# A change to a kernel

A Trainium2 kernel in raw Bass. Each change is traced through the code before it is run; then its result is given, and at the end why.

## The inputs

The reference program's inputs, by name, type and shape:

~~~text
L0_attn_hidden: float32 [16, 256, 128]
L0_attn_W_ctrl: float32 [128, 864]
L0_attn_b_ctrl: float32 [864]
L0_attn_W_block: float32 [64, 2, 2]
L0_attn_qconv_w: float32 [128, 4]
L0_attn_kconv_w: float32 [128, 4]
L0_attn_vconv_w: float32 [128, 4]
L0_attn_rms_m_w: float32 [8]
L0_attn_rms_v_w: float32 [128]
L0_attn_W_out: float32 [256, 128]
L0_attn_b_out: float32 [128]
L0_ffn_w_gate: float32 [352, 128]
L0_ffn_w_up: float32 [352, 128]
L0_ffn_w_down: float32 [128, 352]
~~~

## The kernel

This version passes the check below. Parts that the changes do not touch are left out, as marked.

~~~python
import concourse.bass as bass
from concourse import mybir
from contextlib import ExitStack
NB, NT, D = 16, 256, 128
NH, HD = 16, 8
F = 352
TAPS = 4
CT = 32
EARLY = 10
NC = NT // CT
NM = CT // 2
NTOK = NB * CT
NG = NTOK // 128
# ... lines 14 to 20 left out
def build(nc, hidden, wcols, bcols, conv_rows, conv_cols, wblk, wffn_gate, wffn_up, wffn_down,
          wout, rmsm_col, rmsv_col, b_og, b_out, out, zscr, abscr, rscr):
    fp32, i32 = mybir.dt.float32, mybir.dt.int32
    ALU, ACT, AX = mybir.AluOpType, mybir.ActivationFunctionType, mybir.AxisListType
    MUL, ADD, SUB = ALU.mult, ALU.add, ALU.subtract
    with ExitStack() as ctx:
        def sb(name, shape):
            return ctx.enter_context(nc.sbuf_tensor(name, shape, fp32))
# ... lines 29 to 34 left out
        ident = sb("ident", [128, 128])
        ones_row = sb("ones_row", [1, 128])
        ones_col = sb("ones_col", [128, 1])
        eps = sb("eps", [128, 4])
        w_all = sb("w_all", [128, 928])
        W_UG, W_ANG, W_CAND, W_Q, W_AB, W_OG = 0, 128, 256, 384, 768, 800
# ... lines 41 to 55 left out
        NWQ = 6 * 128 + F
        HID = [sb(f"HID{p}", [128, NG * F]) for p in range(2)]
        HM = sb("HM", [128, NG * F])
        wq_src = HID[1][:, 0:NWQ]
        PQ = sb("PQ", [128, 2, NM, 128])
# ... lines 61 to 65 left out
        w_gu = sb("w_gu", [128, 2, F])
        w_dn = sb("w_dn", [128, 3, 128])
        X = sb("X", [128, NG, 128])
        XR = sb("XR", [128, NG, 128])
        XN = [sb(f"XN{p}", [128, NG, 128]) for p in range(2)]
# ... lines 71 to 76 left out
        SG = [sb(f"SG{i}", [128, F]) for i in range(2)]
        h_s = sb("h_s", [128, 4, NG * F // QB])
        HQT = [sb(f"HQT{i}", [128, 3, 128]) for i in range(2)]
        GT = [sb(f"GT{p}", [128, 512]) for p in range(2)]
        GL = sb("GL", [128, 512])
        GG = sb("GG", [128, 512])
        V2, SM = sb("V2", [128, 512]), sb("SM", [128, 512])
        v_s = sb("v_s", [128, 2, NG])
        XNT = [sb(f"XNT{p}", [128, NB, CT]) for p in range(2)]
        Z = sb("Z", [128, NZ, NTOK])
        AB = sb("AB", [32, NTOK])
        CAND, UPD, RET = sb("CAND", [128, 512]), sb("UPD", [128, 512]), sb("RET", [128, 512])
        YA, YN = sb("YA", [128, 512]), sb("YN", [128, 512])
        OC = sb("OC", [128, 2, NTOK])
        VSQ = V2
# ... lines 92 to 98 stand in the diff
        BC = [sb(f"BC{p}", [128, 2, 2, NM]) for p in range(2)]
        GA = [sb(f"GA{p}", [128, 2, NM]) for p in range(2)]
        A1B0 = sb("A1B0", [128, 2, NM])
        T1, T2 = sb("T1", [128, LO, NM]), sb("T2", [128, LO, NM])
        KH = [sb(f"KH{p}", [128, NM, 2, LO]) for p in range(2)]
        S = sb("S", [128, 2 * NM + 1, 2, HD, HD])
        MP = sb("MP", [128, 2, LO, HD])
        PD = sb("PD", [128, 2, 2, HD])
        DT = [sb(f"DT{p}", [128, NM, 2, LO]) for p in range(2)]
        OP = sb("OP", [128, 2, 128])
        OS = sb("OS", [128, 128])
        VP = sb("VP", [128, LO, 3])
# ... lines 111 to 117 stand in the diff
        XT_B, GATE_B, UP_B, HT_B, M_B, V_B = (bank(n) for n in ("XT_B", "GATE_B", "UP_B", "HT_B", "M_B", "V_B"))
# ... lines 119 to 124 stand in the diff
        x_in, xr_in, z_st, ro_st, oc_in, out_st = (sem(n) for n in (
            "x_loaded", "residual_loaded", "z_stored", "reads_stored", "outs_loaded", "out_stored"))
        lb_qkv, lb_in = two("relaid_qkv_loaded"), two("relaid_rest_loaded")
        ab_in, ab_st = two("alpha_beta_loaded"), sem("alpha_beta_stored")
        zq_st, vo_st, ov_in = sem("z_qkv_stored"), sem("vec_stored"), sem("vec_outs_loaded")
        names = ("ln_stats ln_aggr ln_std ln_rstd xn_ready pj_done pj_evac f_evac n_ready f_ready sc_ready "
                 "rc_done sq_ready ss_ready st_ready ri_ready prepb cq_ready reads_early prod pred delta outer osum state gs "
                 "vprod vec reads rd_red r_odd rsq rms_sum rms_sd rms_inv vsq fin_m fin_v vsd vinv v2 sm outsum out_ready "
                 "qxd qxp xq_tr xqt gu sg hmul qhd qhp ht_tr ht dn gl gg og gt").split()
        s = {n: sem(n) for n in names}
        block = ctx.enter_context(nc.Block())
        def num(ch):
            return 2 * ch[0] + ch[1]
        def move(ch, d):
            return ch[0] + (ch[1] + d) // 2, (ch[1] + d) % 2
        def past(value):
            return not isinstance(value, int) or value > 0
        def counts(eng, *values):
            return [x if isinstance(x, int) else eng.snap(eng.to_reg(x)) for x in values]
        def steps_of(eng, ch):
            start = num(ch) * CT if isinstance(ch[0], int) else (num(ch) * CT) % NT
            return bass.ds(start if isinstance(start, int) else eng.snap(eng.to_reg(start), min_val=0, max_val=NT - CT), CT)
        def run_chunks(eng, before, body, after):
# ... lines 148 to 150 left out
            with eng.Fori(1, NC // 2 - 1) as i:
                body((i, 0), None)
                body((i, 1), None)
            for c in (NC - 2, NC - 1):
                body((c // 2, c % 2), c)
            after()
        def has(c, d):
            return c is None or 0 <= c + d < NC
# ... lines 159 to 175 left out
        def heads(ap):
            return ap.rearrange("q (h i) m -> q h i m", i=HD)
        def coef(ap):
            return bcast(ap, 2, HD)
        def prepb_norm(eng, tt, ch):
# ... lines 181 to 185 left out
            if past(NM * (c - 1)):
                eng.wait_ge(s["state"], NM * (c - 1))
            if past(6 * (c - 2) + 4):
                eng.wait_ge(s["reads"], 6 * (c - 2) + 4)
            lb = LB[p][:, :, 0:2, :].rearrange("q (h i) n t -> q h i (n t)", i=HD)
            tt(QK[p][:, :, :, :].rearrange("q (h i) n t -> q h i (n t)", i=HD), lb,
                            bcast(sr[:, :, :], 2, HD), MUL).then_inc(s["prepb"], 1)
# ... lines 193 to 198 left out
        def prepb_pair(eng, tt, ch):
# ... lines 200 to 213 left out
            kh = KH[p][:, :, :, :].rearrange("q m x (h i) -> q x h i m", i=HD)
# ... lines 215 to 227 left out
        def _(sp):
# ... lines 229 to 256 left out
            def load_qkv(ch):
                (k, p), c = ch, num(ch)
                n_zq_st, n_state, n_vec, n_prepb = counts(sp, 16 * c + 16, NM * (c - 1), CT * (c - 1), 14 * (c - 1))
# ... lines 260 to 300 left out
            def before():
# ... lines 302 to 311 left out
                for n, w in enumerate((wffn_gate, wffn_up)):
                    for t in range(3):
                        r = min(128, F - 128 * t)
# ... lines 315 to 321 left out
            def body(ch, c):
                nxt, nxt2, prv, prv2 = move(ch, 1), move(ch, 2), move(ch, -1), move(ch, -2)
                if c == 0:
                    store_qkv(nxt)
                if has(c, 1):
                    load_qkv(nxt)
                if c == 0:
                    store_rest(nxt)
                if has(c, 1):
                    load_rest(nxt)
                if has(c, -2):
                    load_residual(prv2)
                if has(c, -1):
                    relay_vec(prv)
                if has(c, 2):
                    store_qkv(nxt2)
                if has(c, -1):
                    relay_reads(prv)
                if has(c, 2):
                    store_rest(nxt2)
            def after():
                last = (NC // 2 - 1, 1)
                load_residual((NC // 2 - 1, 0))
                relay_vec(last)
                relay_reads(last)
                store_out(sp, (NC // 2 - 1, 0), range(4))
                load_residual(last)
                store_out(sp, last, range(2, 4))
            run_chunks(sp, before, body, after)
        @block.gpsimd
        def _(pool):
# ... lines 353 to 356 left out
            def quant_round(xh, xm, sc, dsem, dval, psem, base, n):
                pool.wait_ge(dsem, dval)
                g.tensor_tensor(xh, xh, xm, ADD).then_inc(psem, 1)
# ... lines 360 to 377 left out
            def h_round(ch):
                c = num(ch)
                quant_round(HID[ch[1]][:, :], HM[:, :], None, s["qhd"], 6 * c + 6, s["qhp"], 4 * c, NG * F)
                g.tensor_tensor(HID[ch[1]][:, :].rearrange("q (n b) -> q n b", b=QB), HID[ch[1]][:, :].rearrange("q (n b) -> q n b", b=QB),
                                bcast(h_s[:, 1, :], 2, QB), MUL).then_inc(s["qhp"], 1)
            def state_slot(p, m):
                return 2 * NM if (p == 0 and m == 0) else NM * p + m
            def reads_times(ch, x, m0, m1, slot, done=s["reads"]):
                p, n = ch[1], m1 - m0
                q = (even if x == 0 else odd)(QK[p], 0)
                g.tensor_tensor(PQ[:, x, m0:m1, :].rearrange("q m (l j) -> q m l j", j=HD),
                                S[:, slot:slot + n].rearrange("q m h i j -> q m (h i) j"),
                                bcast(q[:, :, m0:m1].rearrange("q l m -> q m l"), 3, HD), MUL).then_inc(done, 1)
            def own_delta(ch, m0, m1, done, n):
                p = ch[1]
                g.tensor_tensor(TD[:, m0:m1, :].rearrange("q m (h j) -> q m h j", j=HD),
                                DT[p][:, m0:m1, 0, :].rearrange("q m (h j) -> q m h j", j=HD),
                                bcast(BC[p][:, 1, :, m0:m1].rearrange("q h m -> q m h"), 3, HD), MUL).then_inc(done, n)
            def reads_odd(ch):
                c, p = num(ch), ch[1]
                pool.wait_ge(s["state"], NM * c + NM)
                if past(2 * c):
                    pool.wait_ge(s["rd_red"], 2 * c)
                reads_times(ch, 1, 0, NM, NM * p + 1)
            def reads_even(ch):
                c, p = num(ch), ch[1]
                reads_times(ch, 0, 0, 1, state_slot(p, 0))
                reads_times(ch, 0, 1, NM, NM * p + 1)
                own_delta(ch, 0, NM, s["reads"], 1)
            def early_odd(ch):
                c, p = num(ch), ch[1]
                pool.wait_ge(s["state"], NM * c + EARLY)
                pool.wait_ge(s["rd_red"], 2 * c - 1)
                reads_times(ch, 1, 0, EARLY, NM * p + 1, s["reads_early"])
            def early_even(ch):
                c, p = num(ch), ch[1]
                pool.wait_ge(s["rd_red"], 2 * c)
                reads_times(ch, 0, 0, EARLY, NM * p, s["reads_early"])
                own_delta(ch, 0, EARLY, s["reads_early"], 1)
            def late_reads(ch):
                c, p = num(ch), ch[1]
                pool.wait_ge(s["state"], NM * c + NM)
                reads_times(ch, 1, EARLY, NM, NM * p + 1 + EARLY)
                reads_times(ch, 0, EARLY, NM, NM * p + EARLY)
                own_delta(ch, EARLY, NM, s["reads"], 2)
            def reads_norm(ch):
# ... lines 424 to 427 left out
                for x in range(2):
                    g.tensor_tensor(RO[p][:, :, x:CT:2].rearrange("q (h j) m -> q m h j", j=HD),
                                    R[:, x].rearrange("q m (h j) -> q m h j", j=HD),
                                    bcast(rq[:, x * 32:x * 32 + 32].rearrange("q (m h) -> q m h", h=2), 3, HD),
# ... lines 432 to 451 left out
            def finish(ch):
# ... lines 453 to 458 left out
                g.tensor_tensor(SM[:, :], SM[:, :], XR[:, :, :].rearrange("q g d -> q (g d)"), ADD)\
                    .then_inc(s["out_ready"], 1)
            def before():
                g.memset(wq_src[:, 0:768], 0.0).then_inc(cst, 1)
                g.memset(ident[:, :], 0.0).then_inc(cst, 1)
                g.memset(ones_row[:, :], 1.0).then_inc(cst, 1)
                g.memset(ones_col[:, :], 1.0).then_inc(cst, 1)
                g.memset(eps[:, 0:1], 1e-5).then_inc(cst, 1)
                g.memset(eps[:, 1:2], 1e-12).then_inc(cst, 1)
                g.memset(eps[:, 2:3], 1e-6).then_inc(cst, 1)
                g.memset(S[:, 2 * NM:2 * NM + 1], 0.0).then_inc(cst, 1)
# ... lines 470 to 475 left out
                g.affine_select(out=ident[:, :], in_=ident[:, :], compare_op=ALU.not_equal, fill=1.0, base=0,
# ... lines 477 to 482 left out
                g.tensor_tensor(wq_h[:, :], wq_h[:, :], wq_m[:, :], ADD).then_inc(cact, 1)
# ... lines 484 to 489 left out
            def body(ch, c):
                nxt, nxt2, prv, prv2 = move(ch, 1), move(ch, 2), move(ch, -1), move(ch, -2)
                if c == 0:
                    angle_rest(nxt)
                if has(c, -1):
                    reads_odd(prv)
                x_scaled(ch)
                x_round(ch)
                if c == 0:
                    ret_cand(nxt)
                if has(c, -1):
                    h_round(prv)
                if has(c, -1):
                    reads_even(prv)
                if has(c, 2):
                    angle_rest(nxt2)
                if has(c, 1):
                    prepb_norm(pool, g.tensor_tensor, nxt)
                if has(c, -2):
                    finish(prv2)
                if has(c, 1):
                    prepb_pair(pool, g.tensor_tensor, nxt)
                if c == NC - 1:
# ... lines 513 to 515 left out
                if has(c, -1):
                    reads_norm(prv)
                if has(c, 2):
                    ret_cand(nxt2)
                if c != NC - 1:
                    h_scaled(ch)
                if has(c, -1):
                    gates(prv)
            def after():
                last = (NC // 2 - 1, 1)
                late_reads(last)
                reads_norm(last)
                finish((NC // 2 - 1, 0))
                gates(last)
            run_chunks(pool, before, body, after)
        @block.scalar
        def _(act):
            a = nc.scalar
            def load_x(ch):
# ... lines 535 to 538 left out
                for l in range(4):
                    act.dma_start(X[l * CT:(l + 1) * CT, :, :], hid_g[l, steps, :, :]).then_inc(x_in, 16)
            def ln_sqrt(ch):
                c, p = num(ch), ch[1]
                act.wait_ge(s["ln_aggr"], NG * c + NG)
                a.activation(ln_sd[p][:, :, 0], ln_mv[p][:, :, 1], ACT.Sqrt, bias=eps[:, 0:1]).then_inc(s["ln_std"], 1)
            def ln_normal(ch):
# ... lines 546 to 551 left out
                for t in range(NG):
                    a.activation(XN[p][:, t, :], X[:, t, :], ACT.Identity, bias=ln_sd[p][:, t, 2:3],
# ... lines 554 to 561 left out
            def evac_qkv(ch, n, first=False):
# ... lines 563 to 569 left out
                if first:
                    t0 = TAPS - 1
                    for t in range(t0):
                        a.activation(dst[:, :, t], src[:, :, t], ACT.Silu, bias=conv_bias[:, n, TAPS - 1 - t:TAPS - t])
                a.activation(dst[:, :, t0:], src[:, :, t0:], ACT.Silu, bias=conv_bias[:, n, 0:1]).then_inc(s["pj_evac"], 1)
            def evac_cand(ch):
# ... lines 576 to 579 left out
                a.activation(CAND[:, :], PJ[0][:, :], ACT.Silu, bias=b_all[:, 2:3]).then_inc(s["pj_evac"], 1)
            def evac_ang(ch):
# ... lines 582 to 585 left out
                a.activation(YA[:, :], PJ[1][:, :], ACT.Identity, bias=ang_bias[:, :], scale=1.0 / TWO_PI)\
# ... lines 587 to 593 left out
            def evac_gates(ch):
# ... lines 595 to 600 left out
                a.activation(UPD[:, :], PJ[0][:, :], ACT.Sigmoid, bias=b_all[:, 0:1])
                a.activation(RET[:, :], PJ[0][:, :], ACT.Sigmoid, bias=neg_bug[:, :], scale=-1.0).then_inc(s["pj_evac"], 1)
# ... lines 603 to 605 left out
                a.activation(AB[:, :], PJ[1][0:32, :], ACT.Sigmoid, bias=b_all[0:32, 6:7]).then_inc(s["pj_evac"], 1)
# ... lines 607 to 611 left out
                a.activation(GT[p][:, :], M_B[:, :], ACT.Sigmoid).then_inc(s["gt"], 1)
            def squares(ch):
                (k, p), c = ch, num(ch)
                act.wait_ge(lb_qkv[p], 16 * k + 16)
                if past(c):
                    act.wait_ge(s["ss_ready"], c)
                if past(c - 2):
                    act.wait_ge(s["rms_sum"], c - 2)
                a.activation(SQ[:, :, :], LB[p][:, :, 0:2, :].rearrange("q l n t -> q l (n t)"), ACT.Square)\
                    .then_inc(s["sq_ready"], 1)
            def norms_sqrt(ch):
                c = num(ch)
# ... lines 624 to 630 stand in the diff
                if past(NG * c):
                    act.wait_ge(s["gu"], NG * c)
                a.activation(XQT[:, :], XT_B[:, :], ACT.Copy).then_inc(s["xqt"], 1)
            def silu_gate(ch, t):
                c = num(ch)
                act.wait_ge(s["gu"], NG * c + t + 1)
                if past(NG * c + t - 1):
                    act.wait_ge(s["hmul"], NG * c + t - 1)
                a.activation(SG[t % 2][:, :], GATE_B[:, 0:F], ACT.Silu).then_inc(s["sg"], 1)
            def copy_ht(ch, t):
                c = num(ch)
                act.wait_ge(s["ht_tr"], NG * c + t + 1)
# ... lines 643 to 645 left out
                a.activation(HQT[t % 2][0:F - 256, 2, :], HT_B[0:F - 256, 256:384], ACT.Copy).then_inc(s["ht"], 1)
# ... lines 647 to 658 left out
            def reads_square(ch, banks=R_B):
                c = num(ch)
                act.wait_ge(s["rd_red"], 2 * c + 2)
                if past(c):
                    act.wait_ge(s["rms_sum"], c)
                act.wait_ge(s["ss_ready"], min(c + 3, NC) if isinstance(c, int) else c + 3)
                a.activation(R[:, 0].rearrange("q m l -> q (m l)"), banks[0], ACT.Copy)
                a.activation(RS[:, 0:256], banks[0], ACT.Square, scale=HD ** -0.5)
                act.wait_ge(s["r_odd"], c + 1)
                a.activation(RS[:, 256:512], R[:, 1].rearrange("q m l -> q (m l)"), ACT.Square, scale=HD ** -0.5)\
                    .then_inc(s["rsq"], 1)
            def reads_sqrt(ch):
                c = num(ch)
# ... lines 672 to 678 stand in the diff
                act.wait_ge(s["sm"], c + 1)
                a.activation(VSQ[:, :], OC[:, 1, :], ACT.Square, scale=D ** -0.5).then_inc(s["vsq"], 1)
            def vec_sqrt(ch):
                c = num(ch)
                act.wait_ge(s["fin_v"], c + 1)
                a.activation(v_s[:, 0, :], VV, ACT.Sqrt, bias=eps[:, 2:3]).then_inc(s["vsd"], 1)
            def vec_scale(ch):
                c = num(ch)
                act.wait_ge(s["vinv"], c + 1)
                act.wait_ge(s["sm"], c + 1)
                for t in range(NG):
                    ins = a.activation(V2[:, t * 128:(t + 1) * 128], V_B[:, t * 128:(t + 1) * 128], ACT.Copy,
                                       scale=v_s[:, 1, t:t + 1])
                ins.then_inc(s["v2"], 1)
            def before():
# ... lines 694 to 720 left out
                for n in range(2):
                    act.wait_ge(wt_tr, n + 1)
                    a.activation(w_gu[:, n, :], (GATE_B, UP_B)[n][:, 0:F], ACT.Copy).then_inc(wt_ev, 1)
                act.wait_ge(wt_tr, 3)
                a.activation(w_dn[:, 0:2, :], XT_B[:, 0:256].rearrange("q (n d) -> q n d", d=128), ACT.Copy)
                a.activation(w_dn[0:F - 256, 2, :], XT_B[0:F - 256, 256:384], ACT.Copy).then_inc(wt_ev, 1)
            def body(ch, c):
                nxt, nxt2, prv, prv2 = move(ch, 1), move(ch, 2), move(ch, -1), move(ch, -2)
                if c == 0:
                    sine(nxt)
                    evac_gates(nxt)
                if has(c, 2):
                    ln_sqrt(nxt2)
                    ln_normal(nxt2)
                if has(c, 1):
                    squares(nxt)
                if has(c, -1):
                    reads_odd(prv)
                if has(c, 2):
                    copy_xnt(nxt2)
                copy_xqt(ch)
                if has(c, 1):
                    norms_sqrt(nxt)
                if has(c, 2):
                    evac_ang(nxt2)
                    evac_cand(nxt2)
                if has(c, 3):
                    load_x(move(ch, 3))
                silu_gate(ch, 0)
                if has(c, -2):
                    vec_square(prv2)
                    vec_sqrt(prv2)
                    vec_scale(prv2)
                if has(c, 2):
                    evac_qkv(nxt2, 0)
                silu_gate(ch, 1)
                if has(c, 2):
# ... lines 758 to 761 left out
                if has(c, -1):
                    reads_square(prv)
# ... lines 764 to 766 left out
                if has(c, -1):
                    reads_sqrt(prv)
                if has(c, 2):
                    evac_gates(nxt2)
                if has(c, -1):
                    for t in range(NG):
                        copy_ht(prv, t)
                    silu_down(prv)
                if has(c, -2):
                    store_out(act, prv2, range(4))
                if has(c, 1):
                    out_gate(nxt)
                if c == NC - 1:
                    vec_square(prv)
                    vec_sqrt(prv)
            def after():
                last, last2 = (NC // 2 - 1, 1), (NC // 2 - 1, 0)
                reads_odd(last, R_LAST)
                vec_scale(last2)
                reads_square(last, R_LAST)
                reads_sqrt(last)
                for t in range(NG):
                    copy_ht(last, t)
                    if t == 1:
                        vec_square(last)
                silu_down(last)
                vec_sqrt(last)
                vec_scale(last)
                store_out(act, last, range(2))
                act.wait_ge(out_st, 64 * NC + 64)
            run_chunks(act, before, body, after)
        @block.vector
        def _(dve):
            v = nc.vector
            def ln_stats(ch):
                (k, p), c = ch, num(ch)
                dve.wait_ge(x_in, 64 * c + 64)
                for t in range(NG):
                    v.bn_stats(ln_st[p][:, t, :], X[:, t, :]).then_inc(s["ln_stats"], 1)
# ... lines 806 to 816 left out
            def quant_scale(src, q, ds, base):
                v.tensor_reduce(q[:, 0, :], src.rearrange("q (n b) -> q n b", b=QB), AX.X, ALU.max,
# ... lines 819 to 850 left out
            def h_round(ch):
                (k, p), c = ch, num(ch)
                for n, (op, factor) in enumerate(((ADD, HM[:, :]), (SUB, HM[:, :]), (MUL, bcast(h_s[:, 1, :], 2, QB)))):
                    dve.wait_ge(s["qhd"], 6 * c + 6)
                    dve.wait_ge(s["qhp"], 4 * c + 1 + n)
                    h = HID[p][:, :]
                    if op is MUL:
                        h = h.rearrange("q (n b) -> q n b", b=QB)
                    v.tensor_tensor(h, h, factor, op).then_inc(s["qhp"], 1)
            def h_mul(ch, t):
                c = num(ch)
                dve.wait_ge(s["sg"], NG * c + t + 1)
# ... lines 863 to 875 stand in the diff
                v.reciprocal(sr[:, :, :], sr[:, :, :]).then_inc(s["ri_ready"], 1)
            def pair_dots(ch):
                c = num(ch)
                dve.wait_ge(s["prepb"], 14 * c + 3)
                if past(14 * (c - 1) + 6):
                    dve.wait_ge(s["prepb"], 14 * (c - 1) + 6)
                v.tensor_reduce(CQ[:, :, :, :].rearrange("q x h m -> q (x h) m"),
                                PR[:, :, :, :].rearrange("q x (h i) m -> q (x h) m i", i=HD), AX.X, ADD)\
                    .then_inc(s["cq_ready"], 1)
            def angle_round(ch):
                c = num(ch)
                dve.wait_ge(s["pj_evac"], 8 * c + 2)
                if past(c):
                    dve.wait_ge(s["f_ready"], c)
                v.tensor_scalar(YN[:, :], YA[:, :], ROUND_INT, ROUND_INT, ADD, SUB).then_inc(s["n_ready"], 1)
            def rotations(ch):
                (k, p), c = ch, num(ch)
                dve.wait_ge(s["pj_evac"], 8 * c + 7)
                if past(16 * c):
                    dve.wait_ge(z_st, 16 * c)
# ... lines 896 to 908 stand in the diff
                v.reciprocal(rq[:, :], rq[:, :]).then_inc(s["rms_inv"], 1)
            def vec_inv(ch):
                c = num(ch)
                dve.wait_ge(s["vsd"], c + 1)
                v.reciprocal(v_s[:, 1, :], v_s[:, 0, :]).then_inc(s["vinv"], 1)
            def final_sum(ch):
                c = num(ch)
                dve.wait_ge(s["v2"], c + 1)
                dve.wait_ge(s["fin_m"], c + 1)
                dve.wait_ge(out_st, 64 * c + 64)
                v.tensor_tensor(SM[:, :], M_B[:, :], V2[:, :], ADD).then_inc(s["sm"], 1)
            def finish_last(ch):
# ... lines 921 to 926 left out
                v.tensor_tensor(SM[:, :], SM[:, :], XR[:, :, :].rearrange("q g d -> q (g d)"), ADD)\
                    .then_inc(s["out_ready"], 1)
            def vec_step(ch, t, part):
# ... lines 930 to 938 left out
                else:
                    dve.wait_ge(s["vprod"], n + 1)
                    v.tensor_reduce(VH[p][:, :, 0:2, t], VP[:, :, :].rearrange("q (g e) f -> q g e f", e=2), AX.X, ADD)\
                        .then_inc(s["vec"], 1)
            def pair_step(ch, m, fill):
                (k, p), c = ch, num(ch)
                n = NM * c + m
                qk, lb = QK[p], LB[p]
                slot = 2 * NM if (p == 0 and m == 0) else NM * p + m
# ... lines 948 to 951 left out
                v.tensor_tensor(MP[:, :, :, :], state, bcast(qk[:, :, 1, t0:t0 + 2].rearrange("q l t -> q t l"), 3, HD),
# ... lines 953 to 955 left out
                v.tensor_reduce(PD[:, :, :, :].rearrange("q x h j -> q (x h) j"),
                                MP[:, :, :, :].rearrange("q x (h i) j -> q (x h) j i", i=HD), AX.X, ADD)\
# ... lines 958 to 964 left out
                v.tensor_tensor(OP[:, :, :].rearrange("q x (h i j) -> q (x h) i j", i=HD, j=HD),
                                bcast(KH[p][:, m, :, :].rearrange("q x (h i) -> q (x h) i", i=HD), 3, HD),
                                bcast(DT[p][:, m, :, :].rearrange("q x (h j) -> q (x h) j", j=HD), 2, HD), MUL)\
# ... lines 968 to 970 left out
                v.tensor_tensor(OS[:, :], OP[:, 0, :], OP[:, 1, :], ADD).then_inc(s["osum"], 1)
                vec_step(ch, t0 + 1, 1)
                dve.wait_ge(s["osum"], n + 1)
                if m == NM - 1:
                    if past(7 * (c - 1) + 3):
                        dve.wait_ge(s["reads"], 6 * (c - 1) + 3)
                for hl in range(2):
                    ins = v.scalar_tensor_tensor(S[:, NM * p + m + 1, hl].rearrange("q i j -> q (i j)"),
                                                 S[:, slot, hl].rearrange("q i j -> q (i j)"), GA[p][:, hl, m:m + 1],
                                                 OS[:, hl * 64:(hl + 1) * 64], MUL, ADD)
                ins.then_inc(s["state"], 1)
            def before():
# ... lines 983 to 987 left out
                v.tensor_scalar(ang_bias[0:64, :], b_all[0:64, 1:2], 1.0 / TWO_PI, 0.25, MUL, ADD)
# ... lines 989 to 994 left out
                for j in (2, 1, 0):
                    dve.wait_ge(cact_d, 3 - j)
                    v.tensor_tensor(tap_sum[:, :, j], tap_sum[:, :, j + 1], conv_col[:, :, j], ADD).then_inc(cact_d, 1)
# ... lines 998 to 1000 left out
                v.tensor_tensor(half[:, :], ident[:, 0:64], ident[:, 64:128], ADD).then_inc(cact_d, 1)
# ... lines 1002 to 1005 left out
                        v.tensor_scalar(w_rot[:, f, :, e], half[:, :], blk[:, f, e:e + 1], None, MUL)
                for n in range(2):
                    ins = v.tensor_scalar(w_os[:, n, :], w_o[:, n, :], rms_cols[:, n:n + 1], None, MUL)
                ins.then_inc(cv, 1)
                ln_stats((0, 1))
                dve.wait_ge(s["ln_stats"], 2 * NG)
                ln_aggregate((0, 1))
                ln_inverse((0, 1))
                angle_round((0, 0))
                dve.wait_ge(wf_in, 112)
                quant_scale(wq_src[:, :], wq_s, cvd, 0)
# ... lines 1017 to 1023 stand in the diff
                prepb_pair(dve, v.tensor_tensor, (0, 0))
            H_MUL = (6, 9, 10, 12)
            H_MUL_LAST = (5, 8, 9, 10)
            def body(ch, c):
                (k, p) = ch
                nxt, nxt2, prv, prv2 = move(ch, 1), move(ch, 2), move(ch, -1), move(ch, -2)
                end = c == NC - 1
                h_muls = H_MUL_LAST if end else H_MUL
                dve.wait_ge(lb_in[p], 16 * k + 16)
                def fill(m):
                    if c == 0:
                        if m == 0:
                            angle_round(nxt)
                        if m == 3:
                            rotations(nxt)
# ... lines 1039 to 1045 left out
                            ln_aggregate(nxt2)
                        if m == 1:
                            ln_inverse(nxt2)
                        if m == 5:
                            angle_round(nxt2)
                        if m == 14:
                            rotations(nxt2)
                    if m == 1:
                        x_magic(ch)
                    if has(c, -2):
                        if m == (6 if end else 7):
                            vec_inv(prv2)
# ... lines 1058 to 1066 stand in the diff
                    if m == 9 and has(c, 1):
                        pair_dots(nxt)
# ... lines 1069 to 1076 stand in the diff
                        h_magic(ch)
                dve.wait_ge(s["prepb"], 14 * num(ch) + 14)
                if past(16 * (num(ch) - 1)):
                    dve.wait_ge(vo_st, 16 * (num(ch) - 1))
                for m in range(NM):
                    pair_step(ch, m, fill)
            def after():
# ... lines 1084 to 1090 stand in the diff
                final_sum(last)
                finish_last(last)
            run_chunks(dve, before, body, after)
        @block.tensor
        def _(pe):
            mm, tr = nc.tensor.matmul, nc.tensor.transpose
            def turn(c, u):
                if u < 2:
                    if past(2 * c - 1 + u):
                        pe.wait_ge(s["f_evac"], 2 * c - 1 + u)
                else:
                    if past(8 * c + u - 1):
                        pe.wait_ge(s["pj_evac"], 8 * c + u - 1)
            TURNS = ((1, W_ANG), (2, W_CAND), (3, -1), (4, -1), (5, -1), (6, W_UG), (7, W_AB))
            def transpose_xn(ch):
# ... lines 1106 to 1108 left out
                for t in range(NG):
                    ins = tr(PJ[0][:, t * 128:(t + 1) * 128], XN[p][:, t, :], ident[:, :])
                ins.then_inc(s["pj_done"], 1)
            def project(ch, u, col, first=False):
# ... lines 1113 to 1116 left out
                if col < 0:
                    o = PJ[u % 2][:, :].rearrange("q (b t) -> q b t", t=CT)
                    mm(o, w_tap[:, u - 3, TAPS - 1, :], XNT[p][:, :, :], start=True, stop=False)
                    for j in range(TAPS - 1):
                        back, w = TAPS - 1 - j, w_tap[:, u - 3, j, :]
                        if not first:
                            mm(o[:, :, 0:back], w, XNT[1 - p][:, :, CT - back:], start=False, stop=False)
                        ins = mm(o[:, :, back:], w, XNT[p][:, :, 0:CT - back], start=False, stop=(j == TAPS - 2))
                else:
                    w = 32 if col == W_AB else 128
                    ins = mm(PJ[u % 2][0:w, :].rearrange("q (b t) -> q b t", t=CT), w_all[:, col:col + w],
                             XNT[p][:, :, :], start=True, stop=True)
                ins.then_inc(s["pj_done"], 1)
            def rotate(ch):
                c = num(ch)
                for f in range(2):
                    turn(c, 8 + f)
                    pe.wait_ge(s["sc_ready"], c + 1)
                    mm(PJ[f][:, :], w_rot[:, f].rearrange("q g e -> q (g e)"), YA[:, :], start=True, stop=True)\
                        .then_inc(s["pj_done"], 1)
            def transpose_xq(ch):
                c = num(ch)
                pe.wait_ge(s["qxp"], 4 * c + 4)
                if past(c - 1):
                    pe.wait_ge(s["rsq"], c - 1)
                for t in range(NG):
                    ins = tr(XT_B[:, t * 128:(t + 1) * 128], XH[:, t * 128:(t + 1) * 128], ident[:, :])
                ins.then_inc(s["xq_tr"], 1)
            def reads_sum(ch, x):
                c = num(ch)
                if x == 0:
                    pe.wait_ge(s["xqt"], min(c + 2, NC) if isinstance(c, int) else c + 2)
                elif past(NG * c):
                    pe.wait_ge(s["ht"], NG * c)
                pe.wait_ge(s["reads"], 6 * c + (1 if x else 4))
                o = R_B[x]
                for i in range(HD):
                    pq = PQ[:, x].rearrange("q m (h i j) -> q m h i j", i=HD, j=HD)[:, :, :, i, :]
                    ins = mm(o.rearrange("q (m h j) -> q m h j", h=2, j=HD), ident[:, :], pq, start=(i == 0),
                             stop=(i == HD - 1 and x == 1))
                if x == 0:
                    ins = mm(o, ident[:, :], TD[:, :, :].rearrange("q m l -> q (m l)"), start=False, stop=True)
                ins.then_inc(s["rd_red"], 1)
            def reads_sum_last(ch, x, m0, m1):
                c = num(ch)
                if m0 == 0:
                    pe.wait_ge(s["f_evac"], 2 * NC)
                    pe.wait_ge(s["reads_early"], 1 if x else 3)
                else:
                    pe.wait_ge(s["reads"], 6 * c + (1 if x else 4))
                o = R_LAST[x][:, m0 * LO:m1 * LO]
                for i in range(HD):
                    pq = PQ[:, x, m0:m1].rearrange("q m (h i j) -> q m h i j", i=HD, j=HD)[:, :, :, i, :]
                    ins = mm(o.rearrange("q (m h j) -> q m h j", h=2, j=HD), ident[:, :], pq, start=(i == 0),
                             stop=(i == HD - 1 and x == 1))
                if x == 0:
# ... lines 1173 to 1178 stand in the diff
                if past(NG * c + t):
                    pe.wait_ge(s["sg"], NG * c + t)
                mm(GATE_B[:, 0:F], XQT[:, t * 128:(t + 1) * 128], w_gu[:, 0, :], start=True, stop=True)
                if past(NG * c + t):
                    pe.wait_ge(s["hmul"], NG * c + t)
                mm(UP_B[:, 0:F], XQT[:, t * 128:(t + 1) * 128], w_gu[:, 1, :], start=True, stop=True)\
                    .then_inc(s["gu"], 1)
            def down(ch, t):
                c = num(ch)
                if t == 0:
                    pe.wait_ge(s["qhp"], 4 * c + 4)
                    if past(c):
                        pe.wait_ge(s["vsd"], c)
                    pe.wait_ge(s["r_odd"], min(c + 1, NC - 1) if isinstance(c, int) else c + 1)
                    if past(c):
                        pe.wait_ge(s["v2"], c)
                if t < NG:
                    if past(NG * c + t):
                        pe.wait_ge(s["ht"], NG * c + t)
                    for n in range(3):
                        w = min(128, F - 128 * n)
                        ins = tr(HT_B[0:w, n * 128:(n + 1) * 128], HID[ch[1]][:, t * F + 128 * n:t * F + 128 * n + w], ident[:, :])
                    ins.then_inc(s["ht_tr"], 1)
                if t > 0:
                    u = t - 1
                    pe.wait_ge(s["ht"], NG * c + u + 1)
                    for n in range(3):
                        w = min(128, F - 128 * n)
                        ins = mm(V_B[:, u * 128:(u + 1) * 128], HQT[u % 2][0:w, n, :], w_dn[0:w, n, :],
                                 start=(n == 0), stop=(n == 2))
                    ins.then_inc(s["dn"], 1)
            def out_gate(ch):
# ... lines 1211 to 1213 left out
                for t in range(NG):
                    o = M_B[:, t * 128:(t + 1) * 128]
                    mm(o, ones_row[:, :], bog_row[:, :], start=True, stop=False)
                    ins = mm(o, XNT[p][:, 4 * t:4 * t + 4, :].rearrange("q b t -> q (b t)"), w_all[:, W_OG:W_OG + 128], start=False, stop=True)
                ins.then_inc(s["og"], 1)
            def final_reads(ch):
                c = num(ch)
                pe.wait_ge(oc_in, 16 * c + 16)
                pe.wait_ge(s["gt"], min(c + 3, NC) if isinstance(c, int) else c + 3)
                for t in range(NG):
                    o = M_B[:, t * 128:(t + 1) * 128]
                    mm(o, ones_row[:, :], bout_row[:, :], start=True, stop=False)
                    ins = mm(o, OC[:, 0, t * 128:(t + 1) * 128], w_os[:, 0, :], start=False, stop=True)
                ins.then_inc(s["fin_m"], 1)
            def final_vec(ch):
# ... lines 1229 to 1231 left out
                pe.wait_ge(s["r_odd"], min(c + 2, NC - 1) if isinstance(c, int) else c + 2)
                pe.wait_ge(s["ht"], NG * (c + 1))
                for t in range(NG):
                    mm(V_B[:, t * 128:(t + 1) * 128], OC[:, 1, t * 128:(t + 1) * 128], w_os[:, 1, :], start=True, stop=True)
                for t in range(NG):
                    ins = mm(VV[:, t:t + 1], VSQ[:, t * 128:(t + 1) * 128], ones_col[:, :], start=True, stop=True)
                ins.then_inc(s["fin_v"], 1)
            def before():
                pe.wait_ge(cst, 12)
                transpose_xn((0, 0))
                pe.wait_ge(w_in, 32)
                for u, col in TURNS:
                    if u == 3:
                        pe.wait_ge(cv, 2)
                    project((0, 0), u, col, first=True)
                rotate((0, 0))
# ... lines 1248 to 1255 stand in the diff
                        w = min(128, F - 128 * t)
                        ins = tr((GATE_B, UP_B)[n][:, 128 * t:128 * t + w],
                                 wq_src[0:w, (3 * n + t) * 128:(3 * n + t + 1) * 128], ident[0:w, 0:w])
                    ins.then_inc(wt_tr, 1)
                for t in range(3):
                    w = min(128, F - 128 * t)
                    ins = tr(XT_B[0:w, 128 * t:128 * t + 128], wq_src[:, 768 + 128 * t:768 + 128 * t + w], ident[:, :])
                ins.then_inc(wt_tr, 1)
            def body(ch, c):
                nxt, nxt2, prv, prv2 = move(ch, 1), move(ch, 2), move(ch, -1), move(ch, -2)
                if c == 0:
                    project(nxt, 6, W_UG)
                    project(nxt, 7, W_AB)
                    rotate(nxt)
                    pe.wait_ge(wt_ev, 3)
                if has(c, -1):
# ... lines 1272 to 1277 stand in the diff
                    project(nxt2, *TURNS[1])
                gate_up(ch, 0)
                if has(c, -2):
                    final_reads(prv2)
                    final_vec(prv2)
                for t in range(1, NG):
                    if has(c, 2):
                        project(nxt2, *TURNS[1 + t])
# ... lines 1286 to 1291 stand in the diff
                if has(c, 1):
                    out_gate(nxt)
                if c == NC - 1:
                    reads_sum_last(ch, 1, 0, EARLY)
                if has(c, -1):
                    down(prv, 0)
                    down(prv, 1)
                if has(c, 2):
                    rotate(nxt2)
                if has(c, -1):
                    for t in range(2, NG + 1):
                        down(prv, t)
                if c == NC - 1:
                    reads_sum_last(ch, 0, 0, EARLY)
                    final_vec(prv)
            def after():
# ... lines 1308 to 1313 stand in the diff
                    down(last, t)
                final_vec(last)
                pe.wait_ge(s["sm"], NC)
                final_reads(last)
            run_chunks(pe, before, body, after)
def kernel(**inputs):
    import numpy as np
    import concourse.bacc as bacc
    from concourse.bass_utils import run_bass_kernel_spmd as run
    pre = "L0_attn_"
    x = np.ascontiguousarray(inputs[pre + "hidden"])
    W, b = np.asarray(inputs[pre + "W_ctrl"]), np.asarray(inputs[pre + "b_ctrl"])
# ... lines 1326 to 1359 left out
~~~

## The check

Each version is built for the chip and then run in the instruction-level simulator with its race detector on. The run must end, and the outputs must be finite and agree with the reference within bounds. A version can fail by a data race, a semaphore race, a deadlock, NaN or inf, wrong values, a read of memory that it has not written, or a refusal by the build. The simulator fills memory that was never written with NaN and refuses most reads of bytes that still belong to an earlier tile.

## Change 1, to the kernel above

~~~diff
--- before.py
+++ after.py
@@ -92,7 +92,7 @@
         LB = [sb(f"LB{p}", [128, LO, NZ, CT]) for p in range(2)]
         ABL = [sb(f"ABL{p}", [128, 4, CT]) for p in range(2)]
         SQ = sb("SQ", [128, LO, 2 * CT])
-        ss, sr = sb("ss", [128, 2, 2 * CT]), sb("sr", [128, 2, 2 * CT])
+        sr = sb("sr", [128, 2, 2 * CT])
         QK = [sb(f"QK{p}", [128, LO, 2, CT]) for p in range(2)]
         PR = sb("PR", [128, 2, LO, NM])
         CQ = sb("CQ", [128, 2, 2, NM])
@@ -111,7 +111,7 @@
         R = sb("R", [128, 2, NM, LO])
         TD = sb("TD", [128, NM, LO])
         RS = SQ[:, :, :].rearrange("q l t -> q (l t)")[:, 0:2 * NM * LO]
-        rm, rq = sb("rm", [128, 64]), sb("rq", [128, 64])
+        rq = sb("rq", [128, 64])
         RO = [sb(f"RO{p}", [128, LO, CT]) for p in range(2)]
         VH = [sb(f"VH{p}", [128, HH, 3, CT]) for p in range(2)]
         PJ = [bank("PJ0"), bank("PJ1")]
@@ -119,6 +119,8 @@
         R_B = [XT_B[:, 0:256], HT_B[:, 0:256]]
         R_LAST = [PJ[0][:, 0:256], PJ[1][:, 0:256]]
         VV = HT_B[:, 400:400 + NG]
+        SS = GATE_B[:, F:F + 4 * CT]
+        RM = UP_B[:, F:F + 4 * NM]
         w_in, wc_in, wf_in, cst, cv, cvd, cact, cact_d, wt_tr, wt_ev = (sem(n) for n in (
             "weights_loaded", "conv_weights_loaded", "ffn_weights_loaded", "consts_set", "weights_ready", "weights_scaled", "weights_rounded", "setup_steps",
             "wt_transposed", "wt_copied"))
@@ -624,7 +626,7 @@
                 act.wait_ge(s["ss_ready"], c + 1)
                 if past(14 * (c - 1) + 1):
                     act.wait_ge(s["prepb"], 14 * (c - 1) + 1)
-                a.activation(sr[:, :, :], ss[:, :, :], ACT.Sqrt, bias=eps[:, 1:2]).then_inc(s["st_ready"], 1)
+                a.activation(sr[:, :, :].rearrange("q h t -> q (h t)"), SS, ACT.Sqrt, bias=eps[:, 1:2]).then_inc(s["st_ready"], 1)
             def copy_xqt(ch):
                 c = num(ch)
                 act.wait_ge(s["xq_tr"], c + 1)
@@ -672,7 +674,7 @@
                 act.wait_ge(s["rms_sum"], c + 1)
                 if past(6 * c):
                     act.wait_ge(s["reads"], 6 * c)
-                a.activation(rq[:, :], rm[:, :], ACT.Sqrt, bias=eps[:, 2:3]).then_inc(s["rms_sd"], 1)
+                a.activation(rq[:, :], RM, ACT.Sqrt, bias=eps[:, 2:3]).then_inc(s["rms_sd"], 1)
             def vec_square(ch):
                 (k, p), c = ch, num(ch)
                 act.wait_ge(ov_in, 16 * c + 16)
@@ -863,13 +865,6 @@
                 if past(NG * (c - 1)):
                     dve.wait_ge(s["ht_tr"], NG * (c - 1))
                 v.tensor_tensor(HID[ch[1]][:, t * F:(t + 1) * F], SG[t % 2][:, :], UP_B[:, 0:F], MUL).then_inc(s["hmul"], 1)
-            def sumsq(ch):
-                c = num(ch)
-                dve.wait_ge(s["sq_ready"], c + 1)
-                if past(c):
-                    dve.wait_ge(s["st_ready"], c)
-                v.tensor_reduce(ss[:, :, :], SQ[:, :, :].rearrange("q (h i) t -> q h t i", i=HD), AX.X, ADD)\
-                    .then_inc(s["ss_ready"], 1)
             def inv_norms(ch):
                 c = num(ch)
                 dve.wait_ge(s["st_ready"], c + 1)
@@ -896,13 +891,6 @@
                 for f in range(2):
                     dve.wait_ge(s["pj_done"], 10 * c + 9 + f)
                     v.tensor_tensor(Z[:, 3 + f, :], PJ[f][:, :], UPD[:, :], MUL).then_inc(s["f_evac"], 1)
-            def reads_meansq(ch):
-                c = num(ch)
-                dve.wait_ge(s["rsq"], c + 1)
-                if past(c):
-                    dve.wait_ge(s["rms_sd"], c)
-                v.tensor_reduce(rm[:, :], RS[:, :].rearrange("q (n j) -> q n j", j=HD), AX.X, ADD)\
-                    .then_inc(s["rms_sum"], 1)
             def reads_inv(ch):
                 c = num(ch)
                 dve.wait_ge(s["rms_sd"], c + 1)
@@ -1017,7 +1005,6 @@
                 dve.wait_ge(cact, 1)
                 quant_magic(wq_h[:, :], wq_m[:, :], cvd, 0)
                 rotations((0, 0))
-                sumsq((0, 0))
                 inv_norms((0, 0))
                 prepb_norm(dve, v.tensor_tensor, (0, 0))
                 pair_dots((0, 0))
@@ -1058,9 +1045,7 @@
                         if m == (7 if end else 8):
                             final_sum(prv2)
                     if has(c, 1):
-                        if m == (4 if c == 0 else 3):
-                            sumsq(nxt)
-                        if m == (7 if c == 0 else 5):
+                        if m == (7 if c == 0 else 4):
                             inv_norms(nxt)
                     if m in h_muls:
                         h_mul(ch, h_muls.index(m))
@@ -1069,8 +1054,6 @@
                     if m == (12 if end else 13):
                         h_scale(ch)
                     if has(c, -1):
-                        if m == 11:
-                            reads_meansq(prv)
                         if m == 13:
                             reads_inv(prv)
                     if m == (14 if end else 15):
@@ -1084,7 +1067,6 @@
                 last, last2 = (NC // 2 - 1, 1), (NC // 2 - 1, 0)
                 h_round(last)
                 vec_inv(last2)
-                reads_meansq(last)
                 reads_inv(last)
                 final_sum(last2)
                 vec_inv(last)
@@ -1173,6 +1155,25 @@
                     ins = mm(o, ident[:, :], TD[:, m0:m1, :].rearrange("q m l -> q (m l)"), start=False, stop=True)
                 if m1 == NM:
                     ins.then_inc(s["rd_red"], 1)
+            def sumsq(ch):
+                c = num(ch)
+                pe.wait_ge(s["sq_ready"], c + 1)
+                if past(c):
+                    pe.wait_ge(s["st_ready"], c)
+                for i in range(HD):
+                    ins = mm(SS.rearrange("q (h t) -> q h t", h=2), ident[:, :],
+                             SQ[:, :, :].rearrange("q (h i) t -> q h i t", i=HD)[:, :, i, :],
+                             start=(i == 0), stop=(i == HD - 1))
+                ins.then_inc(s["ss_ready"], 1)
+            def reads_meansq(ch):
+                c = num(ch)
+                pe.wait_ge(s["rsq"], c + 1)
+                if past(c):
+                    pe.wait_ge(s["rms_sd"], c)
+                for j in range(HD):
+                    ins = mm(RM, ident[:, :], RS[:, :].rearrange("q (n j) -> q n j", j=HD)[:, :, j],
+                             start=(j == 0), stop=(j == HD - 1))
+                ins.then_inc(s["rms_sum"], 1)
             def gate_up(ch, t):
                 c = num(ch)
                 pe.wait_ge(s["xqt"], c + 1)
@@ -1248,8 +1249,10 @@
                 pe.wait_ge(wc_in, 128)
                 out_gate((0, 0))
                 transpose_xn((0, 1))
-                for u, col in TURNS[0:5]:
+                for n, (u, col) in enumerate(TURNS[0:5]):
                     project((0, 1), u, col)
+                    if n == 2:
+                        sumsq((0, 0))
                 pe.wait_ge(cact, 4)
                 for n in range(2):
                     for t in range(3):
@@ -1272,6 +1275,8 @@
                     reads_sum(prv, 1)
                 if has(c, 2):
                     transpose_xn(nxt2)
+                if has(c, 1):
+                    sumsq(nxt)
                 transpose_xq(ch)
                 if has(c, 2):
                     project(nxt2, *TURNS[0])
@@ -1286,6 +1291,8 @@
                     gate_up(ch, t)
                     if t == (3 if c == NC - 1 else 2) and has(c, -1):
                         reads_sum(prv, 0)
+                if has(c, -1):
+                    reads_meansq(prv)
                 if has(c, 2):
                     project(nxt2, *TURNS[5])
                     project(nxt2, *TURNS[6])
@@ -1308,6 +1315,7 @@
                 last = (NC // 2 - 1, 1)
                 for x in (1, 0):
                     reads_sum_last(last, x, EARLY, NM)
+                reads_meansq(last)
                 pe.wait_ge(s["sm"], NC - 1)
                 final_reads((NC // 2 - 1, 0))
                 for t in range(NG + 1):
~~~

### Trace

1. The diff in order.
- SBUF tiles `ss` (128 fp32 columns) and `rm` (64) go.
- `SS = GATE_B[:, F:F + 4 * CT]` is columns 352 to 479, and `RM = UP_B[:, F:F + 4 * NM]` is columns 352 to 415.
- ACT `norms_sqrt` reads `SS`; ACT `reads_sqrt` reads `RM`.
- The DVE versions of `sumsq` and `reads_meansq` go, with their calls in `before`, `fill` and `after`; `inv_norms(nxt)` moves from m=5 to m=4 for c>0.
- PE gains `sumsq` and `reads_meansq`, each eight identity matmuls, signalling `ss_ready` and `rms_sum`.
- PE calls: `sumsq((0, 0))` after the third projection of chunk 1; `sumsq(nxt)` before `transpose_xq(ch)`; `reads_meansq(prv)` after the gate_up loop; `reads_meansq(last)` in `after`.

2. Shapes and arithmetic. `SQ` is viewed as `(h i)` with i=8 and 64 time columns, so each moving slice is 2 x 64 = 128 columns, matching `SS`. `RS` has 2*16*16 = 512 elements, so n=64 and each j slice has 64 columns, matching `RM`. The highest column is 480, within the 512 fp32 of a bank. Both outputs are fp32 PSUM written by TensorE from SBUF operands. With an fp32 identity, eight slices add to the former reduction. `start=(i == 0)` overwrites the first slice and the others accumulate. Closed.

3. Can `start=True` in `sumsq` spoil another group in `GATE_B`? The Trainium skill's PSUM page says the first matmul clears written bits over the whole bank, not data. Each `gate_up` matmul is a complete group with `start=True, stop=True`, so no partial sum is open. The same holds for `UP_B`. Closed.

4. Sources and waits. `sumsq` keeps `sq_ready >= c+1` and `st_ready >= c`; `reads_meansq` keeps `rsq >= c+1` and `rms_sd >= c`. ACT `squares` waits `ss_ready >= c` before reusing `SQ`, and `reads_square` waits `ss_ready >= min(c + 3, NC)`. For prv=4 in body 5 that is 7, which is `sumsq` of chunk 6, issued at the top of body 5. `squares` of chunk 6 waits `rms_sum >= 4`, supplied by `reads_meansq` of chunk 3 in body 4. The reuse of `SQ`/`RS` stays ordered.

5. Is there a cycle in body 5? PE does `reads_sum(4,1)`, `transpose_xn(7)`, `sumsq(6)`, `transpose_xq(5)`. ACT does `ln_normal(7)`, `squares(6)`, `reads_odd(4)`, `copy_xnt(7)`, `copy_xqt(5)`, `norms_sqrt(6)`. `squares(6)` needs the reload of chunk 6. Beside `zq_st` 16*7, the printed counts in `load_qkv(6)` are state 16*5, vec 32*5 and prepb 14*5, these three all chunk-4 totals. DVE `inv_norms(6)` at m=4 needs `norms_sqrt(6)`, hence `transpose_xq(5)`, hence `qxp` 24, fed by Pool's rounds after DVE `x_magic` at m=1. No return edge appears. Later, `reads_meansq(4)` needs `rsq` 5, from ACT `reads_square(4)`, which needs `rd_red` 10 from `reads_sum(4,0)`, issued earlier on PE at t=2. No cycle is seen there.

6. First trips. `sumsq((0, 0))` needs `squares((0, 0))` in ACT's `before`, whose placement is in left-out lines. DVE reaches `rotations((0, 0))` and then `inv_norms((0, 0))` as before. No cycle is shown by the printed lines, and the unseen ones are not guessed.

7. Last trips. In `after`, PE issues `reads_sum_last` for both x, then `reads_meansq(last)`, which needs `rsq` 16. Before `reads_square(last)` ACT runs `vec_scale(last2)`, needing `vinv` 15 and `sm` 15. Is `sm` 15 circular with `final_sum(last2)`, which itself needs `v2` 15? PE also waits `sm >= NC - 1` before the `final_reads` of chunk 14, and `final_sum` waits `out_st >= 64*c+64`; both fit counts shifted by one initial increment, so 15 means chunk 13 is summed. `vinv` 15 needs DVE `vec_inv(last2)`, which stands before `reads_inv(last)`. ACT then does `reads_square(last)`, PE the mean square, ACT `reads_sqrt(last)`. No cycle.

8. Bank `GATE_B` before `sumsq(6)`. The earlier ACT reads are `norms_sqrt(5)` and `silu_gate` of chunk 4. Those ACT instructions precede `squares(6)` in ACT's strict FIFO, and `sq_ready` 7 comes from it. The PE write is behind them. Closed.

9. Bank `GATE_B` after `sumsq(6)`. ACT runs `copy_xqt(5)`, which increments `xqt` to 6, and only then `norms_sqrt(6)`, which reads `SS` in `GATE_B`. PE meanwhile goes through `project(nxt2, *TURNS[0])` to `gate_up(5, 0)`: printed waits are `pe.wait_ge(s["xqt"], c + 1)` = 6 and `sg >= 20`, then `mm(GATE_B[:, 0:F], ...)`. Does either wait cover `norms_sqrt(6)`? `xqt` 6 fires before that activation, and `sg` 20 belongs to chunk 4. The project turn waits `f_evac` 2*7-1+1 = 14, chunk 6's rotations, also earlier than this read. Nothing waits `st_ready` 7 until `sumsq(7)` in the next body. So the ACT read of columns 352 to 479 and the PE write of columns 0 to 351 are unordered.

10. Does disjointness of columns save this? The PSUM page states that a TensorE write and a ScalarE or VectorE access in one bank and quadrant collide even at disjoint columns, and that guards must be by bank. All 128 partitions are used on both sides, so every quadrant is shared. This is a bank conflict. In body 0 the same pair exists with `norms_sqrt((0, 1))` and `gate_up((0, 0), 0)`.

11. Bank `UP_B` and `RM`. DVE `h_mul(5, 3)` reads `UP_B[:, 0:F]` at m=12, after `sg` 24. PE, after `gate_up(5, 3)`, issues `reads_meansq(4)` with waits `rsq >= 5` and `rms_sd >= 4` only. `gate_up(5, 3)` waited `hmul` 23, which covers t=2 and not t=3. `rsq` comes from ACT and its printed waits are `rd_red`, `rms_sum`, `ss_ready` and `r_odd`, none carrying `hmul` 24. The write of columns 352 to 415 can meet the DVE read of the same bank. ACT's `reads_sqrt(4)` reading `RM` is likewise unordered with that DVE read.

12. Next use of `UP_B`: `gate_up(6, 0)` waits `xqt` 7, which ACT signals after `reads_sqrt(4)` in its FIFO. That pair closes; the t=3 pair does not.

13. In the setup, `sumsq((0, 0))` fills `SS`, and PE later transposes weights into `GATE_B` after `cact >= 4`. Whether that follows `norms_sqrt((0, 0))` depends on left-out ACT lines, so it is not counted.

14. Weighing. Values, shapes and the semaphore counts hold, and no cycle was found. Two shared banks lost their separation: `GATE_B` between `norms_sqrt(nxt)` and `gate_up(ch, 0)`, and `UP_B` between `h_mul(ch, 3)` and `reads_meansq(prv)`. The `GATE_B` pair is met first, in body 0, and the missing order holds on every schedule, although actual overlap in time depends on timing. The forecast is a race report for a PSUM bank conflict.

Verdict before the run: it fails with a data race (chance of passing: 13 in 100).

### Result

The version failed with a data race.

~~~text
PsumBankConflict: PSUM bank conflict (core 0): PE WRITE(GATE_B) and the earlier Activation READ(GATE_B) both use PSUM bank 3, partitions 0-31, and nothing orders them: the earlier instruction is Activation instruction #67 and engine PE is only synchronized with Activation instructions through #66.
Prior Instruction I-1148 : ACT Activation wait:S[prepb]>=1 out=[dt.float32@sr_set:[[128, 128], [1, 128]]] in=[dt.float32@GATE_B_set+352:[[512, 128], [1, 128]], dt.float32@eps_set+1:[[4, 128], [1, 1]], 1, 0] func=ActivationFunctionType.Sqrt  update:S[st_ready]++1
Current Instruction I-5045 :  PE Matmult wait:S[xqt]>=1 out=[dt.float32@GATE_B_set:[[512, 128], [1, 352]]] in=[dt.float32@w_gu_set:[[704, 128], [1, 352]], dt.float32@XQT_set:[[512, 128], [1, 128]]] start_tensor_calc=True stop_tensor_calc=True tile_size=(128, 128) tile_position=(0, 0) 
~~~

## Trying a fix

Step 9 found this fault: Activation #67, updating st_ready, is norms_sqrt((0, 1)); the PE Matmult waiting xqt>=1 is gate_up((0, 0), 0), synchronized only through #66. Its cure is a st_ready wait. Step 11's UP_B gap needs hmul through t=3 before reads_meansq.

~~~diff
--- before.py
+++ after.py
@@ -1169,4 +1169,5 @@
                 c = num(ch)
                 pe.wait_ge(s["rsq"], c + 1)
+                pe.wait_ge(s["hmul"], min(NG * c + 2 * NG, NG * NC) if isinstance(c, int) else NG * c + 2 * NG)
                 if past(c):
                     pe.wait_ge(s["rms_sd"], c)
@@ -1178,4 +1179,6 @@
                 c = num(ch)
                 pe.wait_ge(s["xqt"], c + 1)
+                if t == 0:
+                    pe.wait_ge(s["st_ready"], min(c + 2, NC) if isinstance(c, int) else c + 2)
                 if past(NG * c + t):
                     pe.wait_ge(s["sg"], NG * c + t)
~~~

The waits order norms_sqrt(nxt) before gate_up(ch, 0) and h_mul(ch, 3) before reads_meansq(prv). Both producers depend on earlier PE work, and the caps 16 and 64 suit the last trips. The h_mul at m=12, or m=10 at the end, precedes reads_inv at m=13. The new risk is a cycle if silu_gate(ch, 3), likely in left-out lines, stands after reads_sqrt(prv); a later hidden race is also possible. Passing is likely. Chance of passing: 80 in 100.

The patched version passed the check.

The run confirms that the `st_ready` order breaks no trip and closes no cycle; it was not run on a chip. This cures the reported fault, with added waits before `gate_up(ch, 0)` and `reads_meansq(prv)`. The `hmul` wait was not tested alone. "The caps 16 and 64" is false: `NC` is 8, so 8 and 32. The place of `silu_gate(ch, 3)` was a guess. Step 13's weight transposes still show no printed `st_ready` wait.

## Why change 1 failed

The deciding rule is in the message and on the Trainium skill's PSUM page: accesses are kept apart by bank and quadrant, whatever the columns. Before the change Sqrt read the SBUF tile `ss`, so the same order of `copy_xqt(ch)` and `norms_sqrt(nxt)` was harmless. A chip would be harmed whenever the two overlap in time: that page reports PSUM_COLLISION and wrong read data.

The trace in hindsight. Steps 9 and 10 decided it, down to the body 0 pair.

False steps:
- Step 2, "The highest column is 480": it is 479.
- Step 7, "`rsq` 16", "`vinv` 15", "`sm` 15", "`v2` 15", "chunk 14", "chunk 13": NC = 256/32 = 8, so 8, 7, 7, 7, chunk 6 and chunk 5.
- Step 9, "Nothing waits `st_ready` 7 until `sumsq(7)`": DVE's `inv_norms` of chunk 6 waits for it in body 5; what holds is that PE's printed lines show no such wait before `gate_up(5, 0)`.

The initial increment in step 7 was inferred. Steps 6 and 13 rested on left-out lines, and neither the message nor the passing run settles what orders step 13's pair. Step 11's `UP_B` pair was not reported, so no run shows it as a fault; the patched version orders it with the `hmul` wait.

To carry over. When a result moves from SBUF into spare columns of a PSUM bank already in use, list every other engine's reads and writes in the same quadrants of that bank. For each one and each new access, check that the later of the two waits, directly or through another engine, for a signal raised by the earlier one or by a later compute instruction or drain of its engine, not for one raised just before it.
